# A change to a kernel

A Trainium2 kernel in raw Bass. Each change is traced through the code before it is run; then its result is given, and at the end why.

## The inputs

From the reference program:

~~~python
kernel_name = 'mk_perceiver_d4_seqx_r4_5fe394'
~~~

The reference program's inputs, by name, type and shape:

~~~text
x: float32 [64, 32, 256]
ctx_1024: float32 [64, 257, 256]
fside_BxSxS2_0: float32 [64, 32, 257]
mask_Bx1xS2x1_bk0: bool [64, 1, 257, 1]
L0_xattn_q1W: float32 [256, 256]
L0_xattn_w1W: float32 [256, 256]
L0_xattn_o1W: float32 [256, 256]
L0_xattn_q2W: float32 [256, 256]
L0_xattn_w2W: float32 [256, 256]
L0_xattn_o2W: float32 [256, 256]
L0_xattn_ffW1: float32 [256, 1024]
L0_xattn_ffb1: float32 [1024]
L0_xattn_ffW2: float32 [1024, 256]
L0_xattn_ffb2: float32 [256]
L0_xattn_g1: float32 [256]
L0_xattn_b1: float32 [256]
L0_xattn_g2: float32 [256]
L0_xattn_b2: float32 [256]
L0_xattn_g3: float32 [256]
L0_xattn_b3: float32 [256]
L0_attn_W_qkv: float32 [256, 768]
L0_attn_b_qkv: float32 [768]
L0_attn_W_out: float32 [256, 256]
L0_attn_b_out: float32 [256]
L0_ffn_gate_w: float32 [256, 8]
L0_ffn_gate_b: float32 [8]
L0_ffn_w1: float32 [8, 256, 512]
L0_ffn_b1: float32 [8, 512]
L0_ffn_w2: float32 [8, 512, 256]
L0_ffn_b2: float32 [8, 256]
L1_xattn_w_q: float32 [256, 256]
L1_xattn_w_kv: float32 [256, 512]
L1_xattn_w_proj: float32 [256, 256]
L1_xattn_w_rel: float32 [1, 16]
L1_attn_Wq: float32 [256, 256]
L1_attn_Wv: float32 [256, 256]
L1_attn_q_norm_w: float32 [16, 16]
L1_attn_v_norm_w: float32 [16, 16]
L1_ffn_Wq: float32 [256, 256]
L1_ffn_bq: float32 [256]
L1_ffn_Wk: float32 [256, 256]
L1_ffn_bk: float32 [256]
L1_ffn_Wv: float32 [256, 256]
L1_ffn_bv: float32 [256]
L1_ffn_Wo: float32 [256, 256]
L1_ffn_bo: float32 [256]
L1_ffn_g1: float32 [256]
L1_ffn_be1: float32 [256]
L1_ffn_g2: float32 [256]
L1_ffn_be2: float32 [256]
L1_ffn_Wg: float32 [256, 8]
L1_ffn_bg: float32 [8]
L1_ffn_We: float32 [8, 256, 256]
L1_ffn_bexp: float32 [8, 256]
L2_xattn_w_sim: float32 [768]
L2_xattn_b_sim: float32 [1]
L2_xattn_W_qv: float32 [1024, 256]
L2_xattn_b_qv: float32 [256]
L2_attn_W_Q: float32 [256, 256]
L2_attn_W_K: float32 [256, 256]
L2_attn_W_V: float32 [256, 256]
L2_ffn_W_exp: float32 [256, 1024]
L2_ffn_b_exp: float32 [1024]
L2_ffn_up_weights: float32 [10, 512, 2, 2]
L2_ffn_up_bias: float32 [1024]
L2_ffn_down_weights: float32 [10, 512, 2, 2]
L2_ffn_W_con: float32 [1024, 256]
L2_ffn_b_con: float32 [256]
L2_ffn_down_bias: float32 [256]
L3_xattn_Wq: float32 [256, 256]
L3_xattn_bq: float32 [256]
L3_xattn_Wk: float32 [256, 256]
L3_xattn_bk: float32 [256]
L3_xattn_Wv: float32 [256, 256]
L3_xattn_bv: float32 [256]
L3_xattn_beta_risk: float32 []
L3_xattn_beta_prio: float32 []
L3_xattn_beta_impl: float32 []
L3_attn_q_w: float32 [16, 64, 256]
L3_attn_q_b: float32 [16, 1, 64]
L3_attn_k_w: float32 [16, 64, 256]
L3_attn_k_b: float32 [16, 1, 64]
L3_attn_v_w: float32 [16, 64, 256]
L3_attn_v_b: float32 [16, 1, 64]
L3_attn_l_w: float32 [256, 1024]
L3_attn_l_b: float32 [1, 256]
L3_ffn_Wr: float32 [256, 16]
L3_ffn_Wg: float32 [16, 256, 128]
L3_ffn_Wu: float32 [16, 256, 128]
L3_ffn_Wd: float32 [16, 128, 256]
L3_ffn_Sg: float32 [256, 256]
L3_ffn_Su: float32 [256, 256]
L3_ffn_Sd: float32 [256, 256]
~~~

## The kernel

This version passes the check below. Parts that the changes do not touch are left out, as marked.

~~~python
import concourse.bass as bass
from concourse import mybir
from contextlib import ExitStack, contextmanager
P = 128
D = 256
KC = D // P
B = 64
S = 32
N = B * S
M = 257
BLK = 512
NB = N // BLK
GT = 128
NG = N // GT
KCH = [(0, 128), (128, 128), (256, 1)]
HALF = BLK // 2
START = 1
# ... lines 18 to 27 left out
class Core:
    BANK = 30
    def __init__(self, nc, ctx, dram):
        self.nc, self.ctx, self.dram = nc, ctx, dram
        self.banks = [[ctx.enter_context(nc.semaphore(f"bank{b}_{i}")) for i in range(self.BANK)]
                      for b in range(2)]
        self.turn = 0
        self.pending = []
# ... lines 36 to 38 left out
            def _(pool):
                for s in self.banks[0]:
                    pool.sem_inc(s, START)
# ... lines 42 to 48 left out
    def keep(self, name, shape, dt=F32):
        return self.ctx.enter_context(self.nc.sbuf_tensor(f"sb_{name}", shape, dt))
# ... lines 51 to 59 left out
        def _(pool):
            for s in stale:
                if core.turn:
                    pool.sem_clear(s)
                pool.sem_inc(s, START)
        yield (block, *bank[:len(names)])
    core.turn += 1
def bcast(ap, n, at=1):
# ... lines 68 to 83 left out
def layer_norm(core, src, dst, scale_shift=None, add=None, jobs=(), mc=KC, parts=None):
# ... lines 85 to 89 left out
    with ExitStack() as mem:
        def sb(name, shape):
            return mem.enter_context(nc.sbuf_tensor(f"{name}_{core.turn}", shape, F32))
# ... lines 93 to 115 left out
        def _(pe):
# ... lines 117 to 134 left out
            def variance(t):
# ... lines 136 to 138 left out
                for g in range(4):
                    for k in range(KC):
                        for b in range(4):
                            at = g * P + b * S
# ... lines 143 to 203 left out
        def _(pool):
            for t in range(NB):
                pool.wait_ge(rstd_ready, START + t + 1)
                if t >= 2:
                    pool.wait_ge(spread, START + t - 1)
                nc.gpsimd.tensor_tensor(diag[:, t % 2, :, :], bcast(core.ident[:, :], 4),
                                        bcast(rstd[:, 4 * t:4 * t + 4], P, 2), ALU.mult).then_inc(diag_ready, 1)
        @block.vector
        def _(dve):
# ... lines 213 to 216 left out
            def scale(t):
# ... lines 218 to 225 left out
                for k in range(KC):
# ... lines 227 to 229 left out
                    if add is not None:
                        dve.wait_ge(scaled, START + t * KC + k + 1)
                        nc.vector.scalar_tensor_tensor(out=dst[:, k, blk(t)], in0=cen[:, k, blk(t)],
                                                       scalar=b[:, k:k + 1], in1=add[:, k, blk(t)], op0=ALU.add,
                                                       op1=ALU.add).then_inc(done, 1)
# ... lines 235 to 255 left out
def linear(core, w, src, dst, bias=None, kind="copy", kc=KC, mc=KC):
    linears(core, (w, src, dst, bias), kind=kind, kc=kc, mc=mc)
def linears(core, *jobs, kind="copy", kc=KC, mc=KC):
# ... lines 259 to 263 left out
    with phase(core, "product_ready", "free_act", "free_dve", "loaded") as (block, ready, free_act, free_dve, loaded):
# ... lines 265 to 279 left out
        def take(eng, which, free):
            eng.sem_inc(free, per)
            for i, (w, src, dst, bias) in enumerate(jobs):
                with eng.Fori(0, NB // unroll) as r:
                    for n in range(unroll * mc):
# ... lines 285 to 288 left out
                        out, got = dst[:, m, blk(r * unroll + u)], core.psum[n][:, :]
# ... lines 290 to 300 left out
            def _(act):
                take(act, 0, free_act)
        @block.vector
        def _(dve):
            take(dve, 1, free_dve)
def start(core):
    nc = core.nc
    with phase(core, "loaded", "set") as (block, loaded, done):
        @block.sync
        def _(sp):
            sp.dma_start(core.x[:, :, :], core.dram["x"].rearrange("(k p) n -> p k n", p=P)).then_inc(loaded, 16)
            for i, (name, tile) in enumerate(core.consts.items()):
                sp.dma_start(tile[:, :], core.dram[name]).then_inc(loaded, 16)
            sp.wait_ge(loaded, START + 16 * (1 + len(core.consts)))
        @block.gpsimd
        def _(pool):
            nc.gpsimd.memset(core.mean_w[:, :], 1.0 / D).then_inc(done, 1)
            nc.gpsimd.memset(core.eps[:, 0:1], 1e-5).then_inc(done, 1)
            nc.gpsimd.memset(core.eps[:, 1:2], 1e-8).then_inc(done, 1)
            pool.wait_ge(done, START + 3)
def load_pending(core, block, loaded):
    pairs, core.pending = core.pending, []
    @block.sync
    def _(sp):
        for tile, source in pairs:
            sp.dma_start(tile, source).then_inc(loaded, 16)
        if pairs:
            sp.wait_ge(loaded, START + 16 * len(pairs))
def chunks(ap):
    return ap.rearrange("(k p) n -> p k n", p=P)
def store(core, src, out):
    with phase(core, "stored") as (block, stored):
        @block.sync
        def _(sp):
            sp.dma_start(chunks(out), src[:, :, :]).then_inc(stored, 16)
            sp.wait_ge(stored, START + 16)
# ... lines 337 to 373 stand in the diff
                ins = nc.vector.tensor_scalar(to, got, b[:, seg:seg + 1], None, ALU.add)
            ins.then_inc(taken, 1)
        @block.gpsimd
        def _(pool):
            for j in range(2):
                nc.gpsimd.memset(o_tok[j][:, :, DH:S], 0.0).then_inc(o_cleared, 1)
            for h in range(4):
# ... lines 381 to 386 stand in the diff
                if n >= 8:
                    pe.wait_ge(taken_act if n % 2 == 0 else taken_dve, START + (n - 8) // 2 + 1)
                w, seg = w_qv if n < SEGS else w_k, n % SEGS
                for k in range(KC):
                    for t in range(NB):
                        ins = pe.matmul(banks[group(t), n % 8, :], w[:, k, seg * S:(seg + 1) * S], xn[:, k, blk(t)],
                                        start=(k == 0), stop=(k == KC - 1))
                ins.then_inc(product_ready, 1)
            def scores(g):
                if g >= 2:
                    pe.wait_ge(masked, START + g - 1)
# ... lines 398 to 405 stand in the diff
                pe.wait_ge(v_ones, START + g // 4 + 1)
                if g >= 2:
                    pe.wait_ge(normed, START + g - 1)
                for n in range(UNITS):
                    u = g * UNITS + n
                    for t in range(NB):
                        ins = pe.matmul(banks[group(t), 2 + g % 2, n * (DH + 1):(n + 1) * (DH + 1)],
# ... lines 413 to 431 stand in the diff
            pe.wait_ge(taken_act, START + SEGS)
# ... lines 433 to 450 stand in the diff
                act.wait_ge(centred, START + g + 1)
                if g >= 2:
                    act.wait_ge(turned, START + g - 1)
                nc.scalar.activation(p[g % 2][:, :, :], s[g % 2][:, :, :], ACT.Exp, scale=scale).then_inc(exped, 1)
            for n in range(0, 2 * SEGS, 2):
                take(act, taken_act, 0, n)
            for g in range(ROUNDS):
                exps(g)
        @block.vector
        def _(dve):
# ... lines 461 to 467 stand in the diff
                    dve.wait_ge(exped, START + g - 1)
                nc.vector.tensor_tensor(s[g % 2][:, :, :], banks[:, g % 2, :].rearrange("p (u s) -> p u s", s=S),
                                        bcast(mask[:, :], UNITS), ALU.add).then_inc(masked, 1)
                dve.wait_ge(masked, START + g + 1)
                nc.vector.tensor_reduce(top[g % 2][:, :], s[g % 2][:, :, :], AX, ALU.max).then_inc(topped, 1)
                dve.wait_ge(topped, START + g + 1)
                nc.vector.tensor_tensor(s[g % 2][:, :, :], s[g % 2][:, :, :], bcast(top[g % 2][:, :], S, 2),
                                        ALU.subtract).then_inc(centred, 1)
            def turn(g):
                dve.wait_ge(exped, START + g + 1)
                if g >= 2:
                    dve.wait_ge(out_ready, START + g - 1)
                nc.vector.transpose(flat(turned_p[g % 2][:, :, :]), flat(p[g % 2][:, :, :])).then_inc(turned, 1)
            def norm(g):
                dve.wait_ge(out_ready, START + g + 1)
                got = banks[:, 2 + g % 2, 0:UNITS * (DH + 1)].rearrange("p (u f) -> p u f", f=DH + 1)
                nc.vector.reciprocal(inv[g % 2][:, :], got[:, :, 0]).then_inc(inverted, 1)
                dve.wait_ge(inverted, START + g + 1)
# ... lines 486 to 497 stand in the diff
                take(dve, taken_dve, 1, n)
                if n >= SEGS:
                    turn_v(n - SEGS - 1)
                    turn_v(n - SEGS)
            dve.wait_ge(o_cleared, START + 2)
            centre(0)
            centre(1)
            for g in range(ROUNDS):
                turn(g)
# ... lines 507 to 515 stand in the diff
    with ExitStack() as mem:
        def sb(name, *shape):
            return [mem.enter_context(nc.sbuf_tensor(f"{name}{j}_{core.turn}", list(shape), F32)) for j in range(2)]
        k_pad = sb("k_pad", P, KC, 4, 4, S)
        v_own = sb("v_own", P, 16, 4, DH + 1)
        s, p, turned_p = sb("s", P, 16, S), sb("p", P, 16, S), sb("turned_p", P, 16, S)
        top, inv, o_tok = sb("top", P, 16), sb("inv", P, QUADS, 4), sb("o_tok", P, 4, 2 * S)
        (block, padded, zeroed, scores_ready, topped, centred, exped, turned, v_made, v_ready, out_ready,
         inverted, normed, kept) = mem.enter_context(
            phase(core, "padded", "zeroed", "scores_ready", "topped", "centred", "exped", "turned", "v_made",
                  "v_ready", "out_ready", "inverted", "normed", "kept"))
# ... lines 527 to 529 left out
        def tokens(g, b=None):
            return slice(g * GT, (g + 1) * GT) if b is None else slice(g * GT + b * S, g * GT + (b + 1) * S)
# ... lines 532 to 536 left out
        def _(pool):
            def pad(g):
                if g >= 2:
                    pool.wait_ge(scores_ready, START + g - 1)
                for c in range(KC):
                    nc.gpsimd.tensor_tensor(
                        k_pad[g % 2][:, c, :, :, :], bcast(k[:, c, tokens(g)].rearrange("p (b s) -> p b s", s=S), 4, 2),
                        bcast(bcast(core.consts["head_of_4"][:, :], 4), S, 3), ALU.mult).then_inc(padded, 1)
# ... lines 545 to 555 left out
        def _(pe):
            def scores(g):
# ... lines 558 to 560 left out
                for c in range(KC):
                    for b in range(4):
                        for r in range(2):
                            half = slice(64 * r, 64 * r + 64)
# ... lines 565 to 579 left out
            def result(g):
                pe.wait_ge(turned, START + g + 1)
                pe.wait_ge(v_ready, START + g + 1)
                if g >= 2:
                    pe.wait_ge(normed, START + g - 1)
# ... lines 585 to 590 left out
                ins.then_inc(out_ready, 1)
# ... lines 592 to 601 left out
        def _(act):
            def own_values(g):
                act.wait_ge(v_made, START + g + 1)
                if g >= 2:
                    act.wait_ge(out_ready, START + g - 1)
# ... lines 607 to 610 left out
            def exps(g):
                act.wait_ge(centred, START + g + 1)
                if g >= 2:
                    act.wait_ge(turned, START + g - 1)
                nc.scalar.activation(p[g % 2][:, :, :], s[g % 2][:, :, :], ACT.Exp, scale=scale).then_inc(exped, 1)
# ... lines 616 to 624 left out
        def _(dve):
            def centre(g):
                dve.wait_ge(scores_ready, START + g + 1)
                if g >= 2:
                    dve.wait_ge(exped, START + g - 1)
# ... lines 630 to 635 left out
            def turn(g):
                dve.wait_ge(exped, START + g + 1)
                if g >= 2:
                    dve.wait_ge(out_ready, START + g - 1)
                nc.vector.transpose(turned_p[g % 2][:, :, :].rearrange("p h s -> p (h s)"),
                                    p[g % 2][:, :, :].rearrange("p h s -> p (h s)")).then_inc(turned, 1)
            def norm(g):
                dve.wait_ge(out_ready, START + g + 1)
                got = o_bank(g)[:, 0:QUADS * 68].rearrange("p (n b f) -> p n b f", n=QUADS, b=4)
                nc.vector.reciprocal(inv[g % 2][:, :, :], got[:, :, :, DH]).then_inc(inverted, 1)
                dve.wait_ge(inverted, START + g + 1)
                nc.vector.tensor_tensor(o_tok[g % 2][:, :, :].rearrange("p b (n f) -> p n b f", f=DH),
                                        got[:, :, :, 0:DH], bcast(inv[g % 2][:, :, :], DH, 3), ALU.mult)\
                  .then_inc(normed, 1)
                dve.wait_ge(normed, START + g + 1)
                for m in range(KC):
                    nc.vector.transpose(out[:, m, tokens(g)].rearrange("p (b s) -> p b s", s=S),
                                        o_tok[g % 2][:, :, m * S:(m + 1) * S]).then_inc(kept, 1)
# ... lines 654 to 664 left out
        def _(pe):
            for m in range(KC):
                for k in range(KC):
                    ins = pe.matmul(core.psum[7][:, m:m + 1], w[:, k, m * P:(m + 1) * P], inner[:, k:k + 1],
                                    start=(k == 0), stop=(k == KC - 1))
            ins.then_inc(made, 1)
        @block.vector
        def _(dve):
            dve.wait_ge(made, START + 1)
            nc.vector.tensor_tensor(outer[:, :], core.psum[7][:, 0:KC], outer[:, :], ALU.add).then_inc(added, 1)
def single_attention(core, q, k, x, wv, out, scale, mask):
    nc = core.nc
    with ExitStack() as mem:
        def sb(name, *shape):
            return [mem.enter_context(nc.sbuf_tensor(f"{name}{j}_{core.turn}", list(shape), F32)) for j in range(2)]
        v_tok, s, p, pt = sb("v_tok", P, 4, D), sb("s", P, 4, P), sb("p", P, 4, P), sb("pt", P, 4, P)
# ... lines 681 to 689 left out
        def _(pe):
# ... lines 691 to 706 left out
            def result(t):
# ... lines 708 to 789 left out
def tail_values(core, wv, tails, mask=None, hidden=None, q=None):
    nc = core.nc
    DH = 16
    with ExitStack() as mem:
        def sb(name, *shape, dt=F32):
            return mem.enter_context(nc.sbuf_tensor(f"{name}_{core.turn}", list(shape), dt))
# ... lines 796 to 799 left out
        (block, loaded, mask_in, made, filled, taken, kept, shown, counted, spread, weighed, hid, scaled) = \
# ... lines 801 to 816 left out
        def _(pool):
            nc.gpsimd.memset(v[:, :, :, DH:DH + 1], 1.0).then_inc(filled, 1)
            if mask is not None:
                pool.wait_ge(mask_in, START + 16)
                nc.gpsimd.tensor_scalar(show[:, :], hide8[:, :], -1.0, 1.0, ALU.mult, ALU.add).then_inc(shown, 1)
        @block.tensor
        def _(pe):
            pe.wait_ge(loaded, START + 16)
            for k in range(KC):
                ins = pe.matmul(core.psum[0][0:B, 0:D], last[:, k, :], wv[:, k, :], start=(k == 0),
                                stop=(k == KC - 1))
            ins.then_inc(made, 1)
            if mask is not None:
                pe.wait_ge(weighed, START + 1)
                pe.matmul(core.psum[1][:, 0:B], core.consts["ones"][0:B, :], diag[:, :], start=True, stop=True)\
                  .then_inc(spread, 1)
        @block.vector
        def _(dve):
# ... lines 835 to 838 left out
            if mask is not None:
# ... lines 840 to 849 left out
                rows = q[:, :, :].rearrange("p k (b s) -> p k b s", s=S)
                nc.vector.tensor_tensor(rows, rows, bcast(bcast(core.psum[1][:, 0:B], KC), S, 3), ALU.mult)\
                  .then_inc(scaled, 1)
def cross_attention(core, q, wk, wv, out, ctx_t, tails, hidden=None, rel=None):
    nc = core.nc
    DH = 16
    masked = hidden is not None
    with ExitStack() as mem:
        def sb(name, *shape):
            return mem.enter_context(nc.sbuf_tensor(f"{name}_{core.turn}", list(shape), F32))
# ... lines 860 to 868 left out
        v_tok, v_tail = two("v_tok", P, 2, 16, DH + 1), sb("v_tail", P, B, 4, DH + 1)
# ... lines 870 to 881 left out
        banks = core.banks8
# ... lines 883 to 915 left out
        def _(pool):
            def pad(b, j):
                nc.gpsimd.tensor_tensor(q_pad[j][:, :, :, :], bcast(q[:, :, blk(b, S)], 2, 2),
                                        bcast(bcast(core.consts["even_odd"][:, :], KC), S, 3), ALU.mult)\
                  .then_inc(padded, 1)
# ... lines 921 to 1127 left out
def cross_single(core, q, out, ctx_t, ctx_rows, row_w, row_src, row_bias, phi=None, phi_w=None, tops=None):
    nc = core.nc
    CONST = BLK - 1
    with ExitStack() as mem:
        def sb(name, *shape):
            return [mem.enter_context(nc.sbuf_tensor(f"{name}{j}_{core.turn}", list(shape), F32)) for j in range(2)]
# ... lines 1134 to 1147 left out
        banks = core.banks8
# ... lines 1149 to 1235 left out
            def output(g, j):
                pe.wait_ge(om_ready, START + g + 1)
                for f in range(KC):
                    ins = pe.transpose(banks[:, 4 + j, D + f * P:D + (f + 1) * P], om[j][:, f * P:(f + 1) * P],
                                       core.ident[:, :])
                ins.then_inc(out_ready, 1)
# ... lines 1242 to 1323 left out
def gates(core, x, parts, w, bias, gate_rows, experts, shared=0, aside=()):
    nc = core.nc
    E = experts
    with ExitStack() as mem:
        def sb(name, shape, dt=F32):
            return mem.enter_context(nc.sbuf_tensor(f"{name}_{core.turn}", shape, dt))
        z, e = sb("z", [P, NG, E]), sb("e", [P, NG, E])
        top, total, inv = (sb(n, [P, NG]) for n in ("top", "total", "inv"))
        best, which = sb("best", [P, NG, 8]), sb("which", [P, NG, 8], U32)
        at = sb("at", [P, NG, 8])
        first, second = sb("first", [P, NG, E]), sb("second", [P, NG, E])
# ... lines 1335 to 1337 left out
        (block, logits_ready, step, exped, found, turned, taken, kept, filled, aside_done, highs) = mem.enter_context(
            phase(core, "logits_ready", "step", "exped", "found", "turned", "taken", "kept", "filled",
                  "aside_done", "highs"))
# ... lines 1341 to 1353 left out
        def _(act):
            for t in range(NB):
                nc.scalar.copy(parts[0][:, :, blk(t)], x[:, :, blk(t)]).then_inc(highs, 1)
            act.wait_ge(step, START + 3)
            nc.scalar.activation(e[:, :, :], z[:, :, :], ACT.Exp).then_inc(exped, 1)
        @block.gpsimd
        def _(pool):
            nc.gpsimd.memset(ones[:, :], 1.0).then_inc(filled, 1)
            for n, f in enumerate(aside):
                f().then_inc(aside_done, 1)
            if aside:
                pool.wait_ge(aside_done, START + len(aside))
        @block.sync
        def _(sp):
            sp.wait_ge(filled, START + 1)
            sp.wait_ge(taken, START + 1)
            sp.dma_start(gate_rows[0:E, :], gate_t[:, :]).then_inc(kept, 16)
            for j in range(shared):
                sp.dma_start(gate_rows[E + j:E + j + 1, :], ones[:, :]).then_inc(kept, 16)
            sp.wait_ge(kept, START + 16 * (1 + shared))
# ... lines 1374 to 1410 left out
def experts_sum(core, kind, x, acc, gate_rows, experts, w1, w2, b1=None, b2=None, hidden=None,
# ... lines 1412 to 1415 left out
    with ExitStack() as mem:
        def sb(name, shape, dt=F32):
            return mem.enter_context(nc.sbuf_tensor(f"{name}_{core.turn}", shape, dt))
# ... lines 1419 to 1437 left out
        banks = core.banks8
# ... lines 1439 to 1457 left out
            def _(pool):
                aside.fetch_source(pool)
                for n in range(2):
                    aside.fetch_stage(pool, n)
                for n in range(aside.STAGES):
                    aside.stage(pool, nc.gpsimd, n)
                    if n + 2 < aside.STAGES:
                        pool.wait_ge(aside.step, aside.done)
                        aside.fetch_stage(pool, n + 2)
                aside.keep_result(pool)
# ... lines 1468 to 1612 left out
def columns_attention(core, x_parts, sources, whole, biases, out):
    nc = core.nc
    CP, UNITS = 2, 4
# ... lines 1616 to 1618 left out
    with ExitStack() as mem:
        def sb(name, *shape, dt=F32):
            return mem.enter_context(nc.sbuf_tensor(f"{name}_{core.turn}", list(shape), dt))
# ... lines 1622 to 1635 left out
        rows = [whole[i % 2][:, :].rearrange("p (k m) -> p k m", k=KC if i < 3 else 8) for i in range(4)]
        @block.sync
        def _(sp):
            for i in range(2, 4):
                sp.wait_ge(w_lows, START + i - 1)
                sp.dma_start(rows[i], chunks(sources[i])).then_inc((v_in, l_in)[i - 2], 16)
# ... lines 1642 to 1707 left out
            def output(t):
                pe.wait_ge(o_lows, START + CP * UNITS * (t + 1))
                pe.wait_ge(w_lows, START + 4)
                for m in range(KC):
                    pe.wait_ge(v_ready, START + 2 * min(UNITS * (t + 1), TOTAL - 1) + m + 1)
                    split_products(pe, work_bank(m), [(wl[0][:, i, m * P:(m + 1) * P], wl[1][:, i, m * P:(m + 1) * P])
                                              for i in range(8)],
                                   [(o_high[:, i, :], o_low[:, i, :]) for i in range(8)]).then_inc(y_made, 1)
# ... lines 1716 to 1804 left out
            def output(t):
                for m in range(KC):
                    dve.wait_ge(y_made, START + KC * t + m + 1)
                    nc.vector.scalar_tensor_tensor(out=out[:, m, blk(t)], in0=work_bank(m), scalar=bl[:, m:m + 1],
                                                   in1=out[:, m, blk(t)], op0=ALU.add, op1=ALU.add).then_inc(y_taken, 1)
# ... lines 1810 to 1822 left out
def linear_attention(core, q, xn, wv, qw, vw, out):
    nc = core.nc
    DH, QUADS, PAIRS = 16, 4, NG // 2
    with ExitStack() as mem:
        def sb(name, *shape):
            return mem.enter_context(nc.sbuf_tensor(f"{name}_{core.turn}", list(shape), F32))
# ... lines 1829 to 1836 left out
        p, o_tok, o_t = two("p", P, 16, S), two("o_tok", P, 4, 2 * S), two("o_t", P, KC, GT)
# ... lines 1838 to 1858 left out
            def pad(g):
                if g >= 2:
                    pool.wait_ge(scores_ready, START + g - 1)
                for c in range(KC):
                    nc.gpsimd.tensor_tensor(
                        q_pad[g % 2][:, c, :, :, :], bcast(q[:, c, tokens(g)].rearrange("p (b s) -> p b s", s=S), 4, 2),
                        bcast(bcast(q_mask[:, c, :], 4), S, 3), ALU.mult).then_inc(padded, 1)
# ... lines 1866 to 1873 left out
        def _(pe):
# ... lines 1875 to 1882 left out
            def squares(t):
                pe.wait_ge(q_squared, START + t + 1)
                for g in range(4 * t, 4 * t + 4):
                    to = sum_bank[:, g * 16:(g + 1) * 16].rearrange("p (n b) -> p n b", b=4)
                    for c in range(KC):
                        for b in range(4):
                            at = (g % 4) * GT + b * S
# ... lines 1890 to 1894 left out
            def scores(g):
# ... lines 1896 to 1898 left out
                for c in range(KC):
                    for b in range(4):
                        for r in range(2):
                            half = slice(64 * r, 64 * r + 64)
# ... lines 1903 to 1907 left out
            def result(g):
# ... lines 1909 to 2027 left out
        def _(dve):
            for n, f in enumerate(steps):
                f().then_inc(step, 1)
                dve.wait_ge(step, START + n + 1)
class Butterfly:
    HIDDEN, STAGES = 4 * D, 10
    def __init__(self, core, mem, name, stage_w, backwards, source, result, row_source=None, row_result=None):
        self.core, self.stage_w, self.backwards = core, stage_w, backwards
        self.source, self.result, self.row_source, self.row_result = source, result, row_source, row_result
        def sb(n, *shape):
            return mem.enter_context(core.nc.sbuf_tensor(f"{name}_{n}", list(shape), F32))
# ... lines 2039 to 2044 left out
        self.stage_in0, self.stage_in1, self.step, self.source_in, self.kept = (
            core.ctx.enter_context(core.nc.semaphore(f"{name}_{n}"))
            for n in ("stage_in0", "stage_in1", "step", "source_in", "kept"))
        self.stage_in = [self.stage_in0, self.stage_in1]
        self.done, self.n_in = 0, 1 + (self.row is not None)
# ... lines 2050 to 2059 left out
    def stage(self, eng, ops, n):
        half = 2 ** self.order[n]
# ... lines 2062 to 2091 left out
def turn_weights(core, src, dst, row=None, row_dst=None):
# ... lines 2093 to 2095 left out
        def _(pe):
            for h in range(8):
                for c in range(KC):
                    ins = pe.transpose(core.psum[h % 4][:, c * P:(c + 1) * P] if h < 4 else
                                       core.psum[h % 4][:, (2 + c) * P:(3 + c) * P],
                                       src[:, c, h * P:(h + 1) * P], core.ident[:, :])
            if row is not None:
                for h in range(8):
                    ins = pe.transpose(core.psum[4][:, h:h + 1], row[:, h * P:(h + 1) * P], core.ident[0:1, 0:1])
            ins.then_inc(turned, 1)
        @block.vector
        def _(dve):
            dve.wait_ge(turned, START + 1)
            for half in range(2):
                nc.vector.tensor_copy(dst[:, 4 * half:4 * half + 4, :],
                                      core.banks8[:, 0:4, half * D:(half + 1) * D]).then_inc(taken, 1)
            if row is not None:
                nc.vector.tensor_copy(row_dst[:, :], core.psum[4][:, 0:8]).then_inc(taken, 1)
def context_mean(core, x, tops, mixed, product):
    nc = core.nc
    nb = BLK // S
    with ExitStack() as mem:
        def sb(name, shape):
            return mem.enter_context(nc.sbuf_tensor(f"{name}_{core.turn}", shape, F32))
# ... lines 2120 to 2123 left out
        block, diag_ready, spread, centred, exped, step, product_made = mem.enter_context(
            phase(core, "diag_ready", "spread", "centred", "exped", "step", "product_made"))
        @block.tensor
        def _(pe):
            for t in range(NB):
                pe.wait_ge(diag_ready, START + t + 1)
                pe.matmul(core.psum[t], core.consts["ones"][:, :], diag[:, :, :].rearrange("p g w -> p (g w)"),
                          start=True, stop=True).then_inc(spread, 1)
        @block.gpsimd
        def _(pool):
            for t in range(NB):
                if t >= 1:
                    pool.wait_ge(spread, START + t)
                nc.gpsimd.tensor_tensor(diag[:, :, :], bcast(core.ident[:, :], 4),
                                        bcast(tops[:, 4 * t:4 * t + 4], P, 2), ALU.mult).then_inc(diag_ready, 1)
            nc.gpsimd.tensor_tensor(product[0][:, :, :], product[1][:, :, :], product[2][:, :, :], ALU.mult)\
              .then_inc(product_made, 1)
            pool.wait_ge(product_made, START + 1)
        @block.scalar
        def _(act):
            for t in range(NB):
                act.wait_ge(centred, START + t + 1)
                nc.scalar.activation(e[:, :, :], z[:, :, :], ACT.Exp).then_inc(exped, 1)
        @block.vector
        def _(dve):
# ... lines 2149 to 2154 left out
            for t in range(NB):
# ... lines 2156 to 2159 left out
                dve.wait_ge(exped, START + t + 1)
# ... lines 2161 to 2172 left out
def perceiver(nc, dram, out, scratch, first=0, layers=12):
    with ExitStack() as ctx:
        core = Core(nc, ctx, dram)
# ... lines 2176 to 2178 left out
        for step in steps[first:layers]:
            with ExitStack() as mem:
                turn = core.turn
                def sb(name, *shape, dt=F32):
                    return mem.enter_context(nc.sbuf_tensor(f"{name}_{turn}", list(shape), dt))
                step(core, sb, scratch)
        store(core, core.x, out)
def weights(core, sb, layer, mats, vecs=()):
    got, pairs = [], []
# ... lines 2188 to 2205 left out
    xn, q, k, o = (sb(n, P, KC, N) for n in ("xn", "q", "k", "o"))
    layer_norm(core, core.x, xn, jobs=((q1, q, None), (k1, k, None)))
    heads_attention(core, q, k, o, 0.25)
    linear(core, o1, o, xn, kind="residual")
# ... lines 2210 to 2213 left out
    linear(core, o2, o, xn, kind="residual")
# ... lines 2215 to 2218 left out
        mlp(core, xn, f1, fb1, f2, fb2, xn, aside=down)
    layer_norm(core, xn, core.x, (g3, b3), add=core.x)
def mlp(core, x, w1, b1, w2, b2, out, aside=None):
    nc = core.nc
    HC = 8
    with ExitStack() as mem:
        h = mem.enter_context(nc.sbuf_tensor(f"h_{core.turn}", [P, 2, HC, BLK], F32))
        block, h_made, h_ready, y_made, y_taken = mem.enter_context(
# ... lines 2227 to 2229 left out
            def _(sp):
                aside.fetch_source(sp)
                for n in range(aside.STAGES):
                    if n >= 2:
                        sp.wait_ge(aside.step, (n - 1) * aside.per_stage())
                    aside.fetch_stage(sp, n)
                aside.keep_result(sp)
        @block.tensor
        def _(pe):
            def first(t):
# ... lines 2240 to 2247 left out
            def second(t):
                pe.wait_ge(h_ready, START + (t + 1) * HC)
                for m in range(KC):
                    if t >= 2:
                        pe.wait_ge(y_taken, START + (t - 2) * KC + m + 1)
# ... lines 2253 to 2255 left out
                    ins.then_inc(y_made, 1)
# ... lines 2257 to 2262 left out
        def _(act):
            for t in range(NB):
                for m in range(HC):
                    act.wait_ge(h_made, START + t * HC + m + 1)
                    if t >= 2:
                        act.wait_ge(y_made, START + (t - 1) * KC)
                    nc.scalar.activation(h[:, t % 2, m, :], core.psum[m % 4], ACT.Gelu, bias=b1[:, m:m + 1])\
                      .then_inc(h_ready, 1)
        @block.vector
        def _(dve):
# ... lines 2273 to 2276 left out
            for t in range(NB):
                dve.wait_ge(h_made, START + (t + 1) * HC)
                for m in range(KC):
                    dve.wait_ge(y_made, START + t * KC + m + 1)
                    nc.vector.scalar_tensor_tensor(out=out[:, m, blk(t)], in0=core.psum[4 + 2 * (t % 2) + m],
                                                   scalar=b2[:, m:m + 1], in1=out[:, m, blk(t)], op0=ALU.add,
                                                   op1=ALU.add).then_inc(y_taken, 1)
                if aside and t + 1 < NB:
# ... lines 2285 to 2293 stand in the diff
    gw, gb = weights(core, sb, "L0_ffn", ["gate_w"], ["gate_b"])
    d = core.dram
    parts = split_tiles(core, sb)
    with ExitStack() as mem:
        xn = mem.enter_context(core.nc.sbuf_tensor("l0_ffn_xn", [P, KC, N], F32))
        layer_norm(core, core.x, xn)
        gates(core, xn, parts, gw, gb, scratch["gates"], 8)
# ... lines 2301 to 2305 left out
def l1_xattn(core, sb, scratch):
    nc = core.nc
    wq, wk, wv, wo, w_rel = weights(core, sb, "L1_xattn", ["w_q", "w_k", "w_v", "w_proj"], ["w_rel"])
    xn, q, o, rel = sb("xn", P, KC, N), sb("q", P, KC, N), sb("o", P, KC, N), sb("rel", P, KC, 2, S)
    layer_norm(core, core.x, xn, jobs=((wq, q, None),))
# ... lines 2311 to 2314 left out
    cross_attention(core, q, wk, wv, o, core.dram["ctx_t"], scratch["tails"], rel=rel)
    linear(core, wo, o, core.x, kind="residual")
def l1_attn(core, sb, scratch):
    wq, wv, qw, vw = weights(core, sb, "L1_attn", ["Wq", "Wv"], ["q_norm_w", "v_norm_w"])
    xn, q = (sb(n, P, KC, N) for n in ("xn", "q"))
    layer_norm(core, core.x, xn, jobs=((wq, q, None),))
    linear_attention(core, q, xn, wv, qw, vw, core.x)
def l1_ffn(core, sb, scratch):
    nc = core.nc
    wq, wk, wv, wo, wg, bq, bk, bv, bo, g1, be1, g2, be2, bg = weights(
        core, sb, "L1_ffn", ["Wq", "Wk", "Wv", "Wo", "Wg"],
        ["bq", "bk", "bv", "bo", "g1", "be1", "g2", "be2", "bg"])
    xn, q, k, o = (sb(n, P, KC, N) for n in ("xn", "q", "k", "o"))
    d = core.dram
    layer_norm(core, core.x, xn, jobs=((wq, q, bq), (wk, k, bk)))
    fold_bias(core, wo, bv, bo)
    heads_attention(core, q, k, o, 0.25, x=xn, wv=wv)
    linear(core, wo, o, q, bias=bo)
    layer_norm(core, q, xn, (g1, be1), add=xn)
# ... lines 2334 to 2338 left out
    layer_norm(core, k, core.x, (g2, be2), add=core.x)
# ... lines 2340 to 2342 left out
    xn, q, hat, mixed, tops = (sb("xn", P, KC, N), sb("q", P, KC, N), sb("hat", P, KC, N),
                               sb("mixed", P, KC, N), sb("tops", P, NG))
# ... lines 2345 to 2351 left out
    linear(core, wqv, (xn, hat, q, mixed), core.x, bias=bqv, kind="residual", kc=8)
def l2_attn(core, sb, scratch):
    wq, wk, wv = weights(core, sb, "L2_attn", ["W_Q", "W_K", "W_V"])
    xn, q, k = (sb(n, P, KC, N) for n in ("xn", "q", "k"))
    layer_norm(core, core.x, xn, jobs=((wq, q, None), (wk, k, None)))
# ... lines 2357 to 2361 left out
    xn, w_down, hb = sb("xn", P, KC, N), sb("w_down", P, 8, D), sb("hb", P, 8)
# ... lines 2363 to 2372 left out
    xn, q, qk, o, phi_w, zero = (sb("xn", P, KC, N), sb("q", P, KC, N), sb("qk", P, KC, N), sb("o", P, KC, N),
                                 sb("phi_w", P, 1), sb("zero", P, 1))
    d = core.dram
    layer_norm(core, core.x, xn, jobs=((wq, q, bq),))
# ... lines 2377 to 2382 left out
    linear(core, wv, o, core.x, bias=bv, kind="residual")
# ... lines 2384 to 2391 left out
        xn = mem.enter_context(core.nc.sbuf_tensor("l3_attn_xn", [P, KC, N], F32))
        layer_norm(core, core.x, xn, parts=x_parts)
# ... lines 2394 to 2398 left out
    xn, no_bias = sb("xn", P, KC, N), sb("no_bias", P, 16)
# ... lines 2400 to 2404 left out
def shape_constants():
# ... lines 2406 to 2411 left out
    return {
# ... lines 2413 to 2422 left out
        "iota16": np.tile(np.arange(16, dtype=f), (128, 1)),
# ... lines 2424 to 2427 left out
def laid_out(inputs):
    import numpy as np
    a = {k: np.asarray(v) for k, v in inputs.items()}
    def vec(b):
        return b.reshape(-1, 128).T
    def heads_cols(w):
        return w.reshape(-1, 16, 16).transpose(0, 2, 1).reshape(-1, 256)
    def cross_rows(w):
        return w.reshape(2, 2, 2, 2, 16, 256).transpose(1, 0, 3, 2, 4, 5).reshape(256, 256)
    out = {"x": a["x"].reshape(2048, 256).T, "ctx": a["ctx_1024"], "ctx_t": a["ctx_1024"].transpose(0, 2, 1),
           "ctx_last_t": a["ctx_1024"][:, 256, :].T,
           "fside": a["fside_BxSxS2_0"].reshape(2048, 257),
           "mask": a["mask_Bx1xS2x1_bk0"].reshape(64, 1, 257)}
# ... lines 2441 to 2446 left out
    for w in ("ffW1", "ffW2"):
        out[n + w] = a[n + w]
    for b in ("ffb1", "ffb2", "g1", "b1", "g2", "b2", "g3", "b3"):
        out[n + b] = vec(a[n + b])
    n = "L0_attn_"
    w, b = a[n + "W_qkv"].reshape(256, 16, 3, 16), a[n + "b_qkv"].reshape(16, 3, 16)
    out[n + "W_qv"] = w[:, :, [0, 2]].reshape(256, 512)
# ... lines 2454 to 2461 stand in the diff
    out[n + "b1"] = a[n + "b1"].reshape(8, 4, 128).transpose(0, 2, 1)
    out[n + "b2"] = a[n + "b2"].reshape(8, 2, 128).transpose(0, 2, 1)
    n = "L1_xattn_"
    out[n + "w_q"], out[n + "w_proj"] = a[n + "w_q"], cross_rows(a[n + "w_proj"])
    out[n + "w_k"], out[n + "w_v"] = a[n + "w_kv"][:, :256], a[n + "w_kv"][:, 256:]
    out[n + "w_rel"] = np.repeat(a[n + "w_rel"].reshape(2, 4, 2).transpose(1, 0, 2).reshape(4, 4), 32, axis=0)
    n = "L1_attn_"
    out[n + "Wq"] = a[n + "Wq"].T
    out[n + "Wv"] = a[n + "Wv"].T.reshape(256, 2, 2, 4, 16).transpose(0, 2, 1, 3, 4).reshape(256, 256)
    out[n + "q_norm_w"], out[n + "v_norm_w"] = vec(a[n + "q_norm_w"].reshape(-1)), vec(a[n + "v_norm_w"].reshape(-1))
# ... lines 2472 to 2474 left out
    for b in ("bq", "bk", "bv", "bo", "g1", "be1", "g2", "be2"):
        out[n + b] = vec(a[n + b])
    out[n + "bg"] = a[n + "bg"].reshape(1, 8)
    out[n + "bexp"] = a[n + "bexp"].reshape(8, 2, 128).transpose(0, 2, 1)
    n = "L2_xattn_"
    out[n + "W_qv"], out[n + "w_sim"] = a[n + "W_qv"], vec(a[n + "w_sim"])
    out[n + "b_sim"], out[n + "b_qv"] = a[n + "b_sim"].reshape(1, 1), vec(a[n + "b_qv"])
# ... lines 2482 to 2508 left out
def kernel(**inputs):
# ... lines 2510 to 2514 left out
    dram = {k: nc.dram_tensor(f"in_{k}", v.shape, mybir.dt.from_np(v.dtype), kind="ExternalInput").ap()
# ... lines 2516 to 2523 left out
~~~

## The check

Each version is built for the chip and then run in the instruction-level simulator with its race detector on. The run must end, and the outputs must be finite and agree with the reference within bounds. A version can fail by a data race, a semaphore race, a deadlock, NaN or inf, wrong values, a read of memory that it has not written, or a refusal by the build. The simulator fills memory that was never written with NaN and refuses most reads of bytes that still belong to an earlier tile.

## Change 1, to the kernel above

~~~diff
--- before.py
+++ after.py
@@ -337,37 +337,41 @@
 def segment_attention(core, xn, w_qv, w_k, b_qv, b_k, wo, bo, out, scale, mask):
     nc = core.nc
     SEGS, DH, UNITS = 16, 16, 16
-    ROUNDS, HALVES = 16, 2
+    ROUNDS, PARTS = 16, 4
+    PART = BLK // PARTS
     ALL = UNITS * ROUNDS
     with ExitStack() as mem:
         def sb(name, *shape):
             return mem.enter_context(nc.sbuf_tensor(f"{name}_{core.turn}", list(shape), F32))
         def two(name, *shape):
             return [sb(f"{name}{j}", *shape) for j in range(2)]
-        qv, kk, v_tok = sb("qv", P, ALL, S), sb("kk", P, ALL, S), sb("v_tok", P, ALL, S)
+        qv, kk, v_tok = sb("qv", P, SEGS, BLK), sb("kk", P, SEGS, BLK), sb("v_tok", P, ALL, S)
         s, p, turned_p = two("s", P, UNITS, S), two("p", P, UNITS, S), two("turned_p", P, UNITS, S)
         top, inv, o_tok = two("top", P, UNITS), two("inv", P, UNITS), two("o_tok", P, UNITS, S)
         (block, product_ready, taken_act, taken_dve, v_turned, v_ones, o_cleared, scores_ready, masked, topped, centred,
-         exped, turned, out_ready, inverted, normed, kept, y_made, y_taken) = mem.enter_context(
+         exped, turned, out_ready, inverted, normed, kept, moved0, moved1, moved2, moved3, y_made, y_taken) = mem.enter_context(
             phase(core, "product_ready", "taken_act", "taken_dve", "v_turned", "v_ones", "o_cleared", "scores_ready",
                   "masked", "topped", "centred", "exped", "turned", "out_ready", "inverted", "normed", "kept",
-                  "y_made", "y_taken"))
+                  "moved0", "moved1", "moved2", "moved3", "y_made", "y_taken"))
+        moved = [moved0, moved1, moved2, moved3]
         banks = core.banks8
         def group(t, rows=S):
             return slice(t * S, t * S + rows)
-        def y_banks(half, m):
-            return banks[:, 0:4, 0:HALF] if half and m else banks[:, 4:8, m * HALF:(m + 1) * HALF]
+        def y_bank(part, m):
+            return banks[:, 4 + 2 * (part % 2) + m, :]
+        def of_unit(rows, u):
+            return rows[:, :, 2 * u:2 * u + 2]
+        def by_unit(tile, g):
+            return tile[:, :, 2 * UNITS * g:2 * UNITS * (g + 1)].rearrange("p s (u t) -> p u s t", t=2)
         def units(g):
             return slice(g * UNITS, (g + 1) * UNITS)
         def flat(tile):
             return tile.rearrange("p u s -> p (u s)")
-        def segment(tile, seg):
-            return tile[:, :, 2 * seg:2 * seg + 2]
         def take(eng, taken, which, n):
             eng.wait_ge(product_ready, START + n + 1)
             tile, b = (qv, b_qv) if n < SEGS else (kk, b_k)
             seg = n % SEGS
-            to, got = segment(tile, seg), banks[:, n % 8, :].rearrange("p (u t) -> p u t", t=2)
+            to, got = tile[:, seg, :], banks[:, n % 8, :]
             if which == 0:
                 ins = nc.scalar.activation(to, got, ACT.Identity, bias=b[:, seg:seg + 1])
             else:
@@ -381,6 +385,19 @@
                 pool.wait_ge(v_turned, START + 4 * (h + 1))
                 nc.gpsimd.memset(v_tok[:, 64 * h:64 * h + 64, DH - 1:DH], 1.0).then_inc(v_ones, 1)
             pool.wait_ge(v_ones, START + 4)
+        @block.sync
+        def _(sp):
+            for part in range(PARTS):
+                sp.wait_ge(kept, START + (part + 1) * ROUNDS // PARTS)
+                for c in range(KC):
+                    for t in range(NB):
+                        at = slice(part * PART, (part + 1) * PART)
+                        to = slice(t * BLK + part * PART, t * BLK + (part + 1) * PART)
+                        for s8 in range(8):
+                            sp.dma_start(xn[s8 * DH:(s8 + 1) * DH, c, to], kk[group(t, DH), 8 * c + s8, at])\
+                              .then_inc(moved[part], 16)
+            for part in range(PARTS):
+                sp.wait_ge(moved[part], START + 16 * 8 * KC * NB)
         @block.tensor
         def _(pe):
             def project(n):
@@ -398,8 +415,8 @@
                 for n in range(UNITS):
                     u = g * UNITS + n
                     for t in range(NB):
-                        ins = pe.matmul(banks[group(t), g % 2, n * S:(n + 1) * S], qv[group(t, DH), u, :],
-                                        kk[group(t, DH), u, :], start=True, stop=True)
+                        ins = pe.matmul(banks[group(t), g % 2, n * S:(n + 1) * S], of_unit(qv[group(t, DH)], u),
+                                        of_unit(kk[group(t, DH)], u), start=True, stop=True)
                 ins.then_inc(scores_ready, 1)
             def result(g):
                 pe.wait_ge(turned, START + g + 1)
@@ -413,19 +430,15 @@
                                         turned_p[g % 2][group(t), n, :], v_tok[group(t), u, DH - 1:S], start=True,
                                         stop=True)
                 ins.then_inc(out_ready, 1)
-            def output(half, n):
-                m, seg = n // SEGS, n % SEGS
-                if n == 0:
-                    pe.wait_ge(kept, START + (half + 1) * ROUNDS // HALVES)
-                if half and n == 0:
-                    pe.wait_ge(y_taken, START + KC)
-                if half and n == SEGS:
-                    pe.wait_ge(normed, START + ROUNDS)
-                at = slice(half * ALL // HALVES, (half + 1) * ALL // HALVES)
-                for t in range(NB):
-                    ins = pe.matmul(y_banks(half, m)[:, t, :], wo[group(t, DH), seg, m * P:(m + 1) * P],
-                                    kk[group(t, DH), at, 2 * seg:2 * seg + 2], start=(seg == 0), stop=(seg == SEGS - 1))
-                if seg == SEGS - 1:
+            def output(part):
+                pe.wait_ge(moved[part], START + 16 * 8 * KC * NB)
+                for m in range(KC):
+                    if part >= 2:
+                        pe.wait_ge(y_taken, START + KC * (part - 2) + m + 1)
+                    for c in range(KC):
+                        x = xn[:, c, :].rearrange("p (t n) -> p t n", t=NB)[:, :, part * PART:(part + 1) * PART]
+                        ins = pe.matmul(y_bank(part, m), wo[:, c, m * P:(m + 1) * P], x, start=(c == 0),
+                                        stop=(c == KC - 1))
                     ins.then_inc(y_made, 1)
             for n in range(2 * SEGS):
                 project(n)
@@ -433,18 +446,13 @@
             pe.wait_ge(taken_dve, START + SEGS)
             scores(0)
             scores(1)
-            pieces = KC * SEGS
-            first = ROUNDS // HALVES + 1
             for g in range(ROUNDS):
-                result(g)
                 if g + 2 < ROUNDS:
                     scores(g + 2)
-                if g >= first:
-                    done = [pieces * (i - first) // (ROUNDS - first) for i in (g, g + 1)]
-                    for n in range(*done):
-                        output(0, n)
-            for n in range(pieces):
-                output(1, n)
+                result(g)
+                if g % 4 == 3 and g >= 7:
+                    output(g // 4 - 1)
+            output(PARTS - 1)
         @block.scalar
         def _(act):
             def exps(g):
@@ -461,7 +469,7 @@
             def turn_v(g):
                 dve.wait_ge(taken_act, START + SEGS // 2)
                 dve.wait_ge(taken_dve, START + SEGS // 2)
-                nc.vector.transpose(flat(v_tok[:, units(g), :]), flat(qv[:, units(g), :])).then_inc(v_turned, 1)
+                nc.vector.transpose(v_tok[:, units(g), :], by_unit(qv, g)).then_inc(v_turned, 1)
             def centre(g):
                 dve.wait_ge(scores_ready, START + g + 1)
                 if g >= 2:
@@ -486,12 +494,12 @@
                 nc.vector.tensor_tensor(o_tok[g % 2][:, :, 0:DH], got[:, :, 1:DH + 1], bcast(inv[g % 2][:, :], DH, 2),
                                         ALU.mult).then_inc(normed, 1)
                 dve.wait_ge(normed, START + g + 1)
-                nc.vector.transpose(flat(kk[:, units(g), :]), flat(o_tok[g % 2][:, :, :])).then_inc(kept, 1)
-            def output(half):
+                nc.vector.transpose(by_unit(kk, g), o_tok[g % 2][:, :, :]).then_inc(kept, 1)
+            def output(part):
                 for m in range(KC):
-                    dve.wait_ge(y_made, START + (m + KC + 1 if half else KC))
-                    to = out[:, m, :].rearrange("p (t h w) -> p t h w", t=NB, h=HALVES)[:, :, half, :]
-                    nc.vector.scalar_tensor_tensor(out=to, in0=y_banks(half, m),
+                    dve.wait_ge(y_made, START + KC * part + m + 1)
+                    to = out[:, m, :].rearrange("p (t n) -> p t n", t=NB)[:, :, part * PART:(part + 1) * PART]
+                    nc.vector.scalar_tensor_tensor(out=to, in0=y_bank(part, m).rearrange("p (t n) -> p t n", t=NB),
                                                    scalar=bo[:, m:m + 1], in1=to, op0=ALU.add, op1=ALU.add)\
                       .then_inc(y_taken, 1)
             for n in range(1, 2 * SEGS, 2):
@@ -507,9 +515,10 @@
                 if g + 2 < ROUNDS:
                     centre(g + 2)
                 norm(g)
-                if g == ROUNDS - 1:
-                    output(0)
-            output(1)
+                if g % 4 == 0 and g >= 8:
+                    output(g // 4 - 2)
+            output(PARTS - 2)
+            output(PARTS - 1)
 def heads_attention(core, q, k, out, scale, x=None, wv=None):
     nc = core.nc
     QUADS, DH = 4, 16
@@ -2285,9 +2294,8 @@
                     for n in stages[t + 1]:
                         aside.stage(dve, nc.vector, n)
 def l0_attn(core, sb, scratch):
-    w_qv, w_k, b_qv, b_k, bo = weights(core, sb, "L0_attn", ["W_qv", "W_k"], ["b_qv", "b_k", "b_out"])
-    wo, xn = sb("wo", P, 16, D), sb("xn", P, KC, N)
-    core.pending.append((wo[:, :, :].rearrange("p s f -> p (s f)"), core.dram["L0_attn_W_out"]))
+    w_qv, w_k, wo, b_qv, b_k, bo = weights(core, sb, "L0_attn", ["W_qv", "W_k", "W_out"], ["b_qv", "b_k", "b_out"])
+    xn = sb("xn", P, KC, N)
     layer_norm(core, core.x, xn)
     segment_attention(core, xn, w_qv, w_k, b_qv, b_k, wo, bo, core.x, 512 ** -0.5, core.consts["mask_pair"])
 def l0_ffn(core, sb, scratch):
@@ -2454,8 +2462,7 @@
     out[n + "W_k"] = np.pad(w[:, :, 1], ((0, 0), (0, 0), (0, 16))).reshape(256, 512)
     out[n + "b_qv"] = np.tile(b[:, [0, 2]].reshape(16, 32).T, (4, 1))
     out[n + "b_k"] = np.tile(np.pad(b[:, 1], ((0, 0), (0, 16))).T, (4, 1))
-    wo = a[n + "W_out"].reshape(16, 16, 256).transpose(1, 0, 2).reshape(16, 4096)
-    out[n + "W_out"], out[n + "b_out"] = np.tile(np.pad(wo, ((0, 16), (0, 0))), (4, 1)), vec(a[n + "b_out"])
+    out[n + "W_out"], out[n + "b_out"] = a[n + "W_out"], vec(a[n + "b_out"])
     n = "L0_ffn_"
     out[n + "gate_w"], out[n + "gate_b"] = a[n + "gate_w"], a[n + "gate_b"].reshape(1, 8)
     out[n + "w1"], out[n + "w2"] = a[n + "w1"], a[n + "w2"]
~~~

### Trace

1. The hunks, in order.
 - Setup: `HALVES` becomes `PARTS = 4`, `PART` = 128. `qv` and `kk` become [128, 16, 512], four `moved` semaphores appear, and `y_bank`, `of_unit` and `by_unit` replace the old views. `take` writes a contiguous segment row.
 - SP: 64 DMAs per part, `kk` to `xn`.
 - PE: `scores` reads through `of_unit`. `output(part)` reads `xn`, writes banks 4 to 7 and waits on `moved` and `y_taken`. The main loop is reordered.
 - DVE: `turn_v` and the last transpose of `norm` use `by_unit`. `output(part)` and its call sites change.
 - Host and weights: `W_out` takes its natural layout and goes through `weights`.

2. Space and semaphores. Old `qv` and `kk` rows: 256*32*4 = 32768 bytes. New: 16*512*4 = 32768 bytes. `wo` falls from 16*256*4 = 16384 bytes to 2*256*4 = 2048 if `weights` chunks it like its neighbours. The phase names count 16 through `kept`, plus 4, plus 2, giving 22 against `BANK = 30`. Targets and strings stand in the same order.

3. Does the new layout name the same values? Before, segment `seg` of unit u sat at `[u, 2*seg:2*seg+2]`. Now the `[seg, 2u:2u+2]` cells hold tokens 2u and 2u+1. `of_unit(...,u)` gives [16, 16, 2], 32 columns in order (seg, t), the old order. For u = 255 the columns are 510 and 511, inside 512. `by_unit(kk, g)` covers columns 32g to 32g+31: 0..31 for g = 0, 224..255 for g = 7, 480..511 for g = 15. The mapping is preserved.

4. Are the operand ranks legal? The old `output` multiplied a [16, 128, 2] moving view into a 256-column 2-D output, so a moving operand and output of different rank were taken. The new stationary operand is [16, 16, 2], and the transposes pair [128, 16, 32] with [128, 16, 16, 2]. Both have 512 elements per partition, and the four-dim form has partition plus three free dims, which fits the 4-D layout that the Trainium skill's SBUF page gives. As a stream, each 32 elements are one unit's (seg, t) row, so 32x32 blocks match. Whether the builder demands equal shapes in `transpose` is not printed; this stays a residual risk.

5. Does `norm` overwrite `kk` that PE still needs? `norm(g)` waits `out_ready` START+g+1. `result(g)` waits `turned`, which follows `exped`, `centred` and `scores_ready` for g. `scores(g)` has therefore finished with columns 32g..32g+31, the only ones overwritten. `scores(g+2)` reads disjoint columns. The old `take` also had ACT and DVE writing interleaved pairs of one tile, so interleaving alone was no fault.

6. SP waits. `START + (part+1)*ROUNDS//PARTS` gives START+4, 8, 12, 16. One `kept` per g means part 0 waits g = 0..3, columns 0..127, which equals `at`; part 3 waits g = 12..15 and reads 384..511. The source rows are `group(t, DH)`, t*32..t*32+15, where the transpose places features 0..15 from the o_tok columns written by `norm`. The target rows s8*16.. of chunk c hold channel (8c+s8)*16+f. Eight s8 values fill all 128 rows and four t values give the four blocks, so every byte that `output` reads is written.

7. Is `xn` free for the DMA? Its readers are the projections. `taken_act` and `taken_dve` reach START+16 before any score, and the `kept` chain starts from scores, so all projection reads are complete. PE reads part 0 while SP writes part 1; columns 0..127 and 128..255 of each block are disjoint.

8. Semaphore counts for `moved`. Each part gets 8*2*4 = 64 DMAs of 16, in total 1024. Every wait asks START+1024, the full sum. The Trainium skill's DMA page warns that intermediate values say nothing about which bytes landed; only the full total is awaited, and each part has its own semaphore. This closes cleanly, for SP's final waits also.

9. PE order, run by hand. g = 0: `scores(2)` waits masked START+1, from `centre(0)`, which DVE does before its loop. Then `result(0)` waits turned START+1. On DVE: `turn(0)`, `centre(2)` (needs scores 2, already issued), `norm(0)` (needs result 0). g = 7: `scores(9)`, `result(7)`, `output(0)`, which needs `kept` START+4 from `norm(3)`. g = 11 gives `output(1)`. g = 15: no scores, `result(15)`, `output(2)`, then `output(3)`. No PE step waits on a DVE step that itself needs a later PE step up to here.

10. DVE order. After `norm(8)`, `output(0)` waits y_made START+1 and +2, issued by PE after `result(7)`. After `norm(12)`, `output(1)` waits START+3 and +4, issued after `result(11)`. The last two waits end at START+8, matching 4*2 increments. PE `output(2)` waits y_taken START+1 and +2; `output(3)` waits START+3 and +4, made at g = 12. `moved[3]` needs `kept` START+16 from `norm(15)`, which precedes DVE's `output(2)`. No cycle forms.

11. PSUM. Scores use banks 0 and 1, results 2 and 3, outputs 4,5 for even parts and 6,7 for odd. Part 2 reuses bank 4 only after y_taken START+1, the read of part 0, m = 0. Projection use of banks 4 to 7 ended with the `taken` waits. The removed `normed` wait guarded banks 0..3, which output no longer touches. Each y matmul is 4*128 = 512 columns, one full bank, `start` at c = 0. Moving scores ahead of results is covered by `masked`: `scores(g+2)` waits for `centre(g)` to have read bank g%2.

12. The remaining arithmetic. The old host code took `W_out` as (seg, feature, out), so row seg*16+f is the natural row and agrees with step 6. `in0` viewed as [128, 4, 128] matches `to`, with one PSUM input. The pending loads are consumed in the phase before; the lines of `weights` are left out, but the call has the form of the others.

13. Forecast: a pass. The riskiest new access is the DMA read of `kk` and overwrite of `xn`, closed by `sp.wait_ge(kept, START + (part + 1) * ROUNDS // PARTS)` and PE's full `moved` wait. The leftover doubt is a refusal of the unequal transpose shapes or the multi-dim stationary view.

Verdict before the run: it passes the check (chance of passing: 72 in 100).

### Result

The version was refused by the build.

~~~text
AssertionError: matmul: the stationary operand (lhsT) lowers to [[8192, 16], [512, 16], [1, 2]], which must be a [K, M] pattern with exactly one free dimension (got 3 dims including the partition dim); slice or rearrange lhsT so its free dims merge (the compiler back end: "RHS AP can only have one free dimension")
  line 2300, in l0_attn: segment_attention(core, xn, w_qv, w_k, b_qv, b_k, wo, bo, core.x, 512 ** -0.5, core.consts["mask_pair"])
  line 401, in segment_attention: @block.tensor
  line 447, in _: scores(0)
  line 418, in scores: ins = pe.matmul(banks[group(t), g % 2, n * S:(n + 1) * S], of_unit(qv[group(t, DH)], u),
~~~

## Trying a fix

Step 13 leaves the multi-dim stationary view as a doubt; the message settles it. In `scores`, `of_unit(qv[group(t, DH)], u)` is the stationary operand: 16 partitions at 8192 elements, 16 segments at step 512, 2 tokens at step 1. Step 512 is not 2 times 1, so the two free dims cannot merge into the one that is required. The change of `qv` to `[P, SEGS, BLK]` set this off; the old unit row held 32 adjacent values. Only `kk` feeds the new DMAs, so `qv` can return to unit rows, with `take` and `turn_v` following. `kk` is the moving operand and keeps segment rows. The other printed stationary operands of this phase, `w`, `turned_p` and `wo`, have one free dim.

~~~diff
--- before.py
+++ after.py
@@ -346,5 +346,5 @@
         def two(name, *shape):
             return [sb(f"{name}{j}", *shape) for j in range(2)]
-        qv, kk, v_tok = sb("qv", P, SEGS, BLK), sb("kk", P, SEGS, BLK), sb("v_tok", P, ALL, S)
+        qv, kk, v_tok = sb("qv", P, ALL, S), sb("kk", P, SEGS, BLK), sb("v_tok", P, ALL, S)
         s, p, turned_p = two("s", P, UNITS, S), two("p", P, UNITS, S), two("turned_p", P, UNITS, S)
         top, inv, o_tok = two("top", P, UNITS), two("inv", P, UNITS), two("o_tok", P, UNITS, S)
@@ -370,7 +370,8 @@
         def take(eng, taken, which, n):
             eng.wait_ge(product_ready, START + n + 1)
-            tile, b = (qv, b_qv) if n < SEGS else (kk, b_k)
+            b = b_qv if n < SEGS else b_k
             seg = n % SEGS
-            to, got = tile[:, seg, :], banks[:, n % 8, :]
+            to = qv[:, :, 2 * seg:2 * seg + 2] if n < SEGS else kk[:, seg, :].rearrange("p (u t) -> p u t", t=2)
+            got = banks[:, n % 8, :].rearrange("p (u t) -> p u t", t=2)
             if which == 0:
                 ins = nc.scalar.activation(to, got, ACT.Identity, bias=b[:, seg:seg + 1])
@@ -416,5 +417,5 @@
                     u = g * UNITS + n
                     for t in range(NB):
-                        ins = pe.matmul(banks[group(t), g % 2, n * S:(n + 1) * S], of_unit(qv[group(t, DH)], u),
+                        ins = pe.matmul(banks[group(t), g % 2, n * S:(n + 1) * S], qv[group(t, DH), u, :],
                                         of_unit(kk[group(t, DH)], u), start=True, stop=True)
                 ins.then_inc(scores_ready, 1)
@@ -470,5 +471,5 @@
                 dve.wait_ge(taken_act, START + SEGS // 2)
                 dve.wait_ge(taken_dve, START + SEGS // 2)
-                nc.vector.transpose(v_tok[:, units(g), :], by_unit(qv, g)).then_inc(v_turned, 1)
+                nc.vector.transpose(flat(v_tok[:, units(g), :]), flat(qv[:, units(g), :])).then_inc(v_turned, 1)
             def centre(g):
                 dve.wait_ge(scores_ready, START + g + 1)
~~~

The stationary operand becomes 32 adjacent columns, the form that built before, and both operands still run in (segment, token) order. `qv` keeps 32768 bytes per partition and no semaphore count moves. The main risk lies behind the first refusal: the last transpose of `norm` still pairs `by_unit(kk, g)`, [128, 16, 16, 2], with [128, 16, 32], and no build has reached it yet. A refusal there, or a wrong block order, would be the second fault. Chance of passing: 60 in 100.

The patched version passed the check.

The pass confirms that `qv` in unit rows with one free dim cures the refusal; the patched version was not run on a chip. It also settles the forecast's other doubt for the last transpose of `norm`: the untouched pairing of `by_unit(kk, g)` with `o_tok` builds and gives right values. Given up is the contiguous segment row for `qv`, which `take` writes in pairs again. The DMAs, `kk` rows and new `output` stay.

## Why change 1 failed

The rule comes from the message: a stationary operand must lower to a [K, M] pattern with exactly one free dimension. Before the change, `qv` was [128, 256, 32], and `qv[group(t, DH), u, :]` put a unit's 32 columns side by side. The moving operand `of_unit(kk[group(t, DH)], u)` keeps two free dims and the patched version passes, so this demand falls on the stationary side.

On a chip. The build refuses this version, so no program exists and nothing reaches a chip.

The trace in hindsight. Step 4 failed. It noted that "The new stationary operand is [16, 16, 2]" and raised no objection; the only matmul precedent it gave was the old `output`, which used a two-free-dim moving view. Its remark that a shape "fits the 4-D layout" was about the transposes. A precedent for the moving operand was carried to the stationary one without a check.

In that old `output` the stationary operand was `wo[group(t, DH), seg, m * P:(m + 1) * P]`, with one free dim, as in the old `scores`. The steps of the new view could be read off the printed shapes before the run.

Step 13 named "the multi-dim stationary view" as leftover doubt but still forecast a pass. The other doubt, unequal transpose shapes, was unfounded for `norm`: the patched version keeps [128, 16, 16, 2] against [128, 16, 32] there and passes. The same pairing in `turn_v` went back to flat views, so no run tested it. The counts in steps 2, 8 and 10 hold on a recount.

To carry over. When a layout change turns a matmul's `lhsT` into a strided view, write out its [step, count] pairs and see whether the free dims merge into one. A multi-dim moving operand in passing code is no precedent for the stationary one.
